# A change to a kernel

A Trainium2 kernel in Tile for eight cores. Each change is traced through the code before it is run; then its result is given, and at the end why.

## The inputs

From the reference program:

~~~python
kernel_name = 'mk_hybrid_d1_jaxref_r8_85cd35'
~~~

The reference program's inputs, by name, type and shape, before any split over the cores:

~~~text
L0_attn_a_x: bfloat16 [2, 2048, 128]
L0_attn_a_Wqkv: bfloat16 [384, 128]
L0_attn_a_Wproj: bfloat16 [128, 128]
L0_attn_a_bproj: bfloat16 [128]
L0_attn_b_W_pe: bfloat16 [8, 62]
L0_attn_b_b_pe: bfloat16 [62]
L0_attn_b_stt_energy: bfloat16 [1, 16, 1, 31]
L0_attn_b_W_fc: bfloat16 [128, 128]
L0_attn_b_gamma: bfloat16 [128]
L0_attn_b_beta: bfloat16 [128]
L0_ffn_ln_gamma: bfloat16 [128]
L0_ffn_ln_beta: bfloat16 [128]
L0_ffn_router_w: bfloat16 [8, 128]
L0_ffn_w12: bfloat16 [8, 1024, 128]
L0_ffn_w3: bfloat16 [8, 128, 512]
~~~

## The kernel

This version passes the check below. Parts that the changes do not touch are left out, as marked.

~~~python
from contextlib import ExitStack, contextmanager
import concourse.bass as bass
from concourse import mybir
from concourse.libnrt import PhysicalAddress, get_dma_mask_from_physical
from concourse.masks import make_identity
from concourse.replica_groups import logical_to_physical_core_id
BF = mybir.dt.bfloat16
F32 = mybir.dt.float32
I32 = mybir.dt.int32
U32 = mybir.dt.uint32
AF = mybir.ActivationFunctionType
ALU = mybir.AluOpType
AX = mybir.AxisListType
ET = mybir.EngineType
ALL = [list(range(8))]
NT = 4
# ... lines 17 to 23 left out
def kernel(tc, ins, outs):
    nc = tc.nc
    ins = {k: v[:] for k, v in ins.items()}
    V, S, G, T = nc.vector, nc.scalar, nc.gpsimd, nc.tensor
    def flat(ap):
        return ap.rearrange("p a b -> p (a b)")
    @contextmanager
    def after(*engines):
        with ExitStack() as st:
            for e in engines:
                prev = next((i for i in reversed(nc.cur_bb.bb.instructions) if i.engine == e), None)
                if prev is not None:
# ... lines 36 to 38 left out
    def ordered(*engines):
# ... lines 40 to 42 left out
        assert nc.cur_bb is bb
        traced = bb.bb.instructions
        start = next(k for k in reversed(range(len(traced))) if traced[k] is last) + 1
# ... lines 46 to 52 left out
    with (
        tc.sbuf_pool(name="const", bufs=1) as cp,
        tc.sbuf_pool(name="work", bufs=2) as wp,
        tc.sbuf_pool(name="one", bufs=1) as op,
        tc.tile_pool(name="dram", bufs=1, space=bass.MemoryType.DRAM) as dp,
        ExitStack() as psum,
    ):
        banks = [psum.enter_context(tc.psum_pool(name=f"bank{i}", bufs=1, reuse_waits="tile")) for i in range(8)]
        class Rot:
            def __init__(self, *idx):
                self.idx, self.k = idx, 0
            def tile(self, shape, dtype, name, tag=None):
                p = banks[self.idx[self.k % len(self.idx)]]
                self.k += 1
                return p.tile(shape, dtype, name=name, tag="bank")
# ... lines 68 to 81 left out
        eps = cp.tile([128, 3], F32, name="eps")
        for i, v in enumerate((1e-5, 1e-10, 1e-6)):
            V.memset(eps[:, i : i + 1], v)
# ... lines 85 to 88 left out
        G.affine_select(out=maskh[:], in_=maskh[:], pattern=[[-8, 16]], compare_op=ALU.is_ge, fill=0.0, base=0, channel_multiplier=1)
        G.affine_select(out=maskh[:], in_=maskh[:], pattern=[[8, 16]], compare_op=ALU.is_ge, fill=0.0, base=7, channel_multiplier=-1)
        mask8 = cp.tile([128, 16, 8], BF, name="mask8")
        G.tensor_copy(mask8[:], maskh[:].unsqueeze(2).broadcast_to([128, 16, 8]))
        pid = G.partition_id()
# ... lines 94 to 100 left out
        G.tensor_copy(q8[:], flat(i84[:]))
        pidf = cp.tile([128, 1], F32, name="pidf")
        G.tensor_copy(pidf[:], r8[:, bass.ds(pid, 1)])
        qf = cp.tile([128, 1], F32, name="qf")
        G.tensor_copy(qf[:], q8[:, bass.ds(pid, 1)])
        b4f = cp.tile([128, 1], F32, name="b4f")
        G.tensor_tensor(b4f[:], pidf[:], qf[:], ALU.subtract)
        b4e = cp.tile([128, 1], F32, name="b4e")
        G.tensor_scalar(b4e[:], b4f[:], 4.0, None, ALU.add)
# ... lines 110 to 113 left out
        G.tensor_tensor(sel_bt[:], sel_bt[:], ge4[:], ALU.mult)
        def stat_tiles(nm):
            return (
                op.tile([128, NT, 6], F32, name=nm + "st"),
                op.tile([128, NT, 2], F32, name=nm + "mv"),
                op.tile([128, NT], F32, name=nm + "rs"),
# ... lines 120 to 123 left out
        def rstd(s, mul, which, a=0, b=NT):
            S.activation(s[2][:, a:b], s[1][:, a:b, 1], AF.Abs_reciprocal_sqrt, bias=eps[:, which : which + 1], scale=mul)
        def preload(func, after):
            d = wp.tile([128, 1], F32, name="dummy")
            S.activation(d[:], after, func)
        def norm(out, xt, s, n, eng=None):
            (eng or V).tensor_scalar(out, xt, s[1][:, n, 0:1], s[2][:, n : n + 1], ALU.subtract, ALU.mult)
        def late_consts(c):
# ... lines 132 to 135 left out
            G.tensor_scalar(pm1f[:], pidf[:], -1.0, None, ALU.add)
            selp = c["selp"] = cp.tile([128, 2, 8], F32, name="selp")
            G.tensor_tensor(selp[:, 0], sel_lt[:], ge4[:], ALU.mult)
            G.tensor_scalar(selp[:, 1], r8[:], pm1f[:], None, ALU.is_lt)
            G.tensor_tensor(selp[:, 1], selp[:, 1], ge4[:], ALU.mult)
            c["par"] = par
            base_s = cp.tile([128, 1], F32, name="base_s")
            G.tensor_scalar(base_s[:], qf[:], 512.0, None, ALU.mult)
# ... lines 144 to 146 left out
            G.tensor_scalar(cntf[:], iu[:], base_s[:], None, ALU.add)
# ... lines 148 to 153 left out
            G.tensor_tensor(wblk[:], wpe_rep[:].unsqueeze(2).broadcast_to([128, 62, 16]), maskh[:].unsqueeze(1).broadcast_to([128, 62, 16]), ALU.mult)
            bpeh = cp.tile([1, 62], BF, name="bpeh")
            G.tensor_copy(bpeh[:, 31:62], bpe_row[:, 31:62])
            G.tensor_scalar(bpeh[:, 0:31], bpe_row[:, 0:31], 0.5, None, ALU.mult)
# ... lines 158 to 165 left out
            c["oall"] = op.tile([128, 8, 2, 256], BF, name="oall")
            c["cid"] = cp.tile([128, 544, 2], BF, name="cid")
            G.memset(c["cid"][:, 542:544, :], 0.0)
        def late_pieces(c):
            rcn = cp.tile([128, 5], F32, name="rcn")
            dg = c["dg"] = cp.tile([128, 5, 128], F32, name="dg")
            zer = cp.tile([128, 1024], BF, name="zer")
            def counts():
                V.reciprocal(rcn[:], c["cntf"][:])
                V.tensor_tensor(rcn[:, 0:1], rcn[:, 0:1], c["posm"][:], ALU.mult)
            def diag(*js):
                def f():
                    for j in js:
                        G.tensor_scalar(dg[:, j, :], identf[:], rcn[:, j : j + 1], None, ALU.mult)
                return f
            def zero():
                G.memset(zer[:], 0.0)
                nc.sync.dma_start(out=c["skew"][:].rearrange("n p c -> p n c"), in_=zer[:].unsqueeze(1).broadcast_to([128, NT, 1024]))
                nc.sync.dma_start(out=c["oall"][:].rearrange("p r a c -> p (r a c)").rearrange("p (u v) -> p u v", u=4), in_=zer[:].unsqueeze(1).broadcast_to([128, 4, 1024]))
            def one(i):
                return lambda: G.tensor_scalar(c["CW"][:, :, :, i, 8:9].rearrange("p a b c -> p (a b) c"), c["cwo"][:].unsqueeze(2), par[:, i : i + 1], None, ALU.mult)
            return {13: counts, 15: diag(0), 17: diag(1), 18: diag(2), 20: diag(3), 22: diag(4), 24: zero, 26: one(0), 28: one(1)}
# ... lines 188 to 196 left out
        with after(ET.SP):
# ... lines 198 to 203 left out
            nc.sync.dma_start(out=flat(stt_hk[:]), in_=ins["L0_attn_b_stt_energy"].rearrange("a h b k -> (a b) (h k)").broadcast_to([128, 496]))
            nc.sync.dma_start(out=gb_bc[:, 0, :], in_=ins["L0_attn_b_gamma"].unsqueeze(0).broadcast_to([128, 128]))
            nc.sync.dma_start(out=gb_bc[:, 1, :], in_=ins["L0_attn_b_beta"].unsqueeze(0).broadcast_to([128, 128]))
        W12 = cp.tile([128, 8, 8, 128], BF, name="W12")
        W3 = cp.tile([128, 8, 4, 128], BF, name="W3")
        kve = op.tile([128, 8, 9], F32, name="kve")
        x1 = op.tile([128, NT, 128], F32, name="x1")
        s1 = stat_tiles("m1")
        C = {}
        identf = cp.tile([128, 128], F32, name="identf")
        lngb = cp.tile([128, 2], F32, name="lngb")
        ebase = cp.tile([128, 4], F32, name="ebase")
        onesf = cp.tile([128, 128], F32, name="onesf")
        tri_s = cp.tile([128, 128], BF, name="tri_s")
        tri = cp.tile([128, 128], BF, name="tri")
        sel_lt = cp.tile([128, 8], F32, name="sel_lt")
        wpe_rep = cp.tile([128, 62], BF, name="wpe_rep")
        wfcT = cp.tile([128, 128], BF, name="wfcT")
        rtT = cp.tile([128, 8], BF, name="rtT")
        par = cp.tile([128, 2], F32, name="par")
        alt = cp.tile([1, 2, 128], BF, name="alt")
        def pool_consts():
            make_identity(nc, identf[:])
            G.tensor_copy(lngb[:], lngb_b[:])
            G.memset(onesf[:], 1.0)
            G.memset(ebase[:], 2.718281828459045)
# ... lines 230 to 236 stand in the diff
            xnT = op.tile([128, 512], BF, name="xnT")
            phik = op.tile([128, NT, 128], BF, name="phik")
            vx = op.tile([128, NT, 129], BF, name="vx")
            phiq = op.tile([128, 512], BF, name="phiq")
            w12m = cp.tile([128, 8, 128], BF, name="w12m")
            w3m = cp.tile([128, 4, 128], BF, name="w3m")
            wprojT = cp.tile([128, 128], BF, name="wprojT")
            kvm = op.tile([128, 16, 8], F32, name="kvm")
            kvs = op.tile([128, 9], F32, name="kvs")
            sa = stat_tiles("a")
            def phi_act(ps):
                e = wp.tile([128, 512], BF, name="phie", bufs=3)[:, 0 : ps.shape[1]]
                S.activation(e, ps, AF.Exp)
                return e
            def phi_dve(out, ps, e):
                V.tensor_scalar(e, e, 1.0, None, ALU.min)
                V.scalar_tensor_tensor(out, ps, 0.0, e, ALU.max, ALU.add)
            with ordered(*STRICT):
                preload(AF.Abs_reciprocal_sqrt, eps[:, 0:1])
                pt = pt_.tile([128, 1024], BF, name="pt", tag="t")
                for j in range(3):
                    T.transpose(pt[:, 128 * j : 128 * j + 128], wq_raw[:, j, :], ident[:])
                S.copy(flat(wqT[:]), pt[:, 0:384])
# ... lines 260 to 264 left out
                rstd(sa, 1.0, 0)
                preload(AF.Exp, sa[2][:, 0:1])
                ptx = [pt_.tile([128, 1024], BF, name=f"ptx{i}", tag="t") for i in range(2)]
# ... lines 268 to 271 left out
                S.copy(xnT[:, 256:512], ptx[1][:, 0:256])
                kps = [p_.tile([128, 2, 128], F32, name=f"kps{i}", tag="p") for i, p_ in enumerate((pp0, pp1))]
                for n in range(NT):
                    T.matmul(kps[n // 2][:, n % 2, :], xnT[:, 128 * n : 128 * n + 128], wqT[:, 1, :], start=True, stop=True)
                vps = pp0.tile([128, 512], F32, name="vps", tag="p")
                for n in range(NT):
                    T.matmul(vps[:, 128 * n : 128 * n + 128], xnT[:, 128 * n : 128 * n + 128], wqT[:, 2, :], start=True, stop=True)
                ek = [phi_act(flat(kps[i][:])) for i in range(2)]
                S.copy(vx[:, :, 0:128], vps[:].rearrange("p (n c) -> p n c", n=NT))
                for i in range(2):
                    phi_dve(phik[:, 2 * i : 2 * i + 2, :].rearrange("p n c -> p (n c)"), flat(kps[i][:]), ek[i])
                pt12 = pt_.tile([128, 1024], BF, name="pt12", tag="t")
                for e in range(8):
                    T.transpose(pt12[:, 128 * e : 128 * e + 128], w12_raw[:, e, :], ident[:])
                S.copy(flat(w12m[:]), pt12[:])
                qps = pp1.tile([128, 512], F32, name="qps", tag="p")
                T.matmul(qps[:], wqT[:, 0, :], xnT[:], start=True, stop=True)
                kvps = pp0.tile([128, 129], F32, name="kvps", tag="p")
                for n in range(NT):
                    T.matmul(kvps[:], phik[:, n, :], vx[:, n, :], start=(n == 0), stop=(n == NT - 1))
                V.tensor_tensor(kvm[:], kvps[:, 0:128].rearrange("p (h m) -> p h m", m=8), mask8[:], ALU.mult)
                V.tensor_copy(kvs[:, 8:9], kvps[:, 128:129])
                V.tensor_reduce(kvs[:, 0:8], kvm[:].rearrange("p h m -> p m h"), AX.X, ALU.add)
                eq = phi_act(qps[:])
                phi_dve(phiq[:], qps[:], eq)
                pt3 = pt_.tile([128, 1024], BF, name="pt3", tag="t")
# ... lines 298 to 300 left out
                S.copy(flat(w3m[:]), pt3[:, 0:512])
                S.copy(wprojT[:], pt3[:, 512:640])
                preload(AF.Abs_reciprocal_sqrt, eps[:, 0:1])
                prj = [p_.tile([128, 2, 128], F32, name=f"prj{i}", tag="prj") for i, p_ in enumerate((pj0, pj1))]
                for n in range(NT):
                    T.matmul(prj[n // 2][:, n % 2, :], ident[:], xb[:, n, :], start=(n % 2 == 0), stop=False, skip_group_check=True)
                for n in range(NT):
                    T.matmul(prj[n // 2][:, n % 2, :], ones[0:1, :], bproj_row[:], start=False, stop=False, skip_group_check=True)
                ptw = pt_.tile([128, 1024], BF, name="ptw", tag="t")
# ... lines 310 to 314 left out
                wrp = pp1.tile([128, 64], F32, name="wrp", tag="p")
                T.matmul(wrp[:, 0:62], flat(rep8[:]), wpe8[:], start=True, stop=True)
                for i in range(2):
                    T.matmul(wrp[:, 62 + i : 63 + i], alt[:, i, :], ones[0:1, 0:1], start=True, stop=True)
                S.copy(wfcT[:], ptw[:, 0:128])
                S.copy(rtT[:], ptw[:, 128:136])
                S.activation(wpe_rep[:, 0:31], wrp[:, 0:31], AF.Copy, scale=0.5)
                S.copy(wpe_rep[:, 31:62], wrp[:, 31:62])
                S.copy(par[:], wrp[:, 62:64])
            with tc.collective(replica_groups=ALL, shared_outs=[W12[:], W3[:], kve[:]], sems=6) as cc:
                s = cc.sems
                def send12(i):
                    cc.remote_dma_broadcast_einops(W12[:, :, 2 * i : 2 * i + 2, :], w12m[:, 2 * i : 2 * i + 2, :], remote_sem=s[i], repeat="R p e f -> S p R e f")
                send12(0)
                cc.remote_dma_broadcast_einops(kve[:], kvs[:], remote_sem=s[5], repeat="R p f -> S p R f")
                cc.remote_dma_broadcast_einops(W3[:], w3m[:], remote_sem=s[4], repeat="R p e f -> S p R e f")
                for i in range(1, 4):
                    send12(i)
                cc.wait_inc(s[5], 16, acquire=[kve[:]])
                with after(ET.Pool):
                    pool_consts()
                    late_consts(C)
                for i in range(4):
                    cc.wait_inc(s[i], 16, acquire=[W12[:, :, 2 * i : 2 * i + 2, :]])
                cc.wait_inc(s[4], 16, acquire=[W3[:]])
            def warm(n):
                jk = pt_.tile([128, 1024], BF, name="jk", tag="t")
                for _ in range(n):
                    T.transpose(jk[:, 0:128], ident[:], ident[:])
            with ordered(*STRICT):
                kvt = op.tile([128, 8, 9], F32, name="kvt")
                V.tensor_tensor(kvt[:], kve[:], sel_bt[:].unsqueeze(2).broadcast_to([128, 8, 9]), ALU.mult)
                kvsum = op.tile([128, 9], F32, name="kvsum")
                V.tensor_reduce(kvsum[:], kvt[:].rearrange("p r f -> p f r"), AX.X, ALU.add)
                KS = op.tile([128, 128], BF, name="KS")
                V.tensor_scalar(KS[:], flat(mask8[:]), kvsum[:, 8:9], None, ALU.mult)
                warm(14)
                KV = op.tile([128, 16, 8], BF, name="KV")
                V.tensor_tensor(KV[:], kvsum[:, 0:8].unsqueeze(1).broadcast_to([128, 16, 8]), mask8[:], ALU.mult)
                attT = op.tile([128, 512], BF, name="attT")
                dn, oo = [], []
                for i in range(2):
                    d_ = (pp0, pp1)[i].tile([128, 256], F32, name=f"dn{i}", tag="p")
                    T.matmul(d_[:], KS[:], phiq[:, 256 * i : 256 * i + 256], start=True, stop=True)
                    dn.append(d_)
                for i in range(2):
                    o_ = (pp0, pp1)[i].tile([128, 256], F32, name=f"oo{i}", tag="p")
                    T.matmul(o_[:], flat(KV[:]), phiq[:, 256 * i : 256 * i + 256], start=True, stop=True)
                    oo.append(o_)
                warm(6)
                for i in range(2):
                    cs_ = slice(256 * i, 256 * i + 256)
                    dq = wp.tile([128, 256], F32, name="dq")
                    S.activation(dq[:], dn[i][:], AF.Square, bias=eps[:, 2:3])
                    S.activation(dq[:], dq[:], AF.Abs_reciprocal_sqrt)
                    V.tensor_tensor(attT[:, cs_], oo[i][:], dq[:], ALU.mult)
                    for n in (2 * i, 2 * i + 1):
                        T.matmul(prj[i][:, n % 2, :], attT[:, 128 * n : 128 * n + 128], wprojT[:], start=False, stop=True, skip_group_check=True)
                warm(14)
                for n in range(NT):
                    V.bn_stats(s1[0][:, n, :], prj[n // 2][:, n % 2, :])
                for n in range(NT):
                    V.bn_aggr(s1[1][:, n, :], s1[0][:, n, :])
                rstd(s1, 1.0 + 1e-5, 1)
                preload(AF.Silu, s1[2][:, 0:1])
                xh1 = op.tile([128, NT, 128], F32, name="xh")
                def x1_copy(i):
# ... lines 382 to 451 stand in the diff
                idx = op.tile([128, NT, 2], F32, name="idx")
                oh = op.tile([128, 2, NT, 8], F32, name="oh")
                mask = op.tile([128, NT, 8], BF, name="mask")
                posl = op.tile([128, NT + 1, 8], F32, name="posl")
                cev = op.tile([128, 8, 8], F32, name=nm + "cev")
                d2 = op.tile([128, NT], F32, name="d2")
                sm = op.tile([128, NT], F32, name="sm")
                p12 = op.tile([128, 2, NT], F32, name="p12")
                gw = op.tile([128, 2, NT, 8], F32, name="gw")
                cm = op.tile([128, 8, 8], F32, name="cm")
                pre = op.tile([128, 8], F32, name="pre")
                kept = op.tile([128, NT, 8], F32, name="kept")
                def r_low():
# ... lines 465 to 475 stand in the diff
                    for n in range(NT):
                        V.max_index(sri[:, n, :], srt[:, n, :], lgs[:, n, :])
                    G.tensor_copy(idx[:], sri[:, :, 0:2])
                def r_onehot():
                    V.tensor_tensor(
                        oh[:].rearrange("p k n e -> p n k e"),
                        r8[:].unsqueeze(1).unsqueeze(1).broadcast_to([128, NT, 2, 8]),
                        idx[:].unsqueeze(3).broadcast_to([128, NT, 2, 8]),
                        ALU.is_equal,
# ... lines 485 to 490 stand in the diff
                        G.tensor_scalar(sm[:], d2[:], 1.0, 1e-12, ALU.add, ALU.add)
                    for n in range(NT):
                        T.matmul(cps[:, NT, :], ones[:], mask[:, n, :], start=(n == 0), stop=(n == NT - 1))
                    for n in range(NT):
                        a, b = divmod(n, 2)
                        for m in range(2 * a):
                            T.matmul(cps[:, n, :], ones[:], mask[:, m, :], start=(m == 0), stop=False)
# ... lines 498 to 504 stand in the diff
                        cc.wait_inc(rsem, 16, acquire=[cev[:]])
                def r_gate():
                    V.reciprocal(p12[:, 0], sm[:])
                    G.tensor_tensor(p12[:, 1], d2[:], p12[:, 0], ALU.mult)
                    G.tensor_tensor(gw[:], oh[:], p12[:].unsqueeze(3).broadcast_to([128, 2, NT, 8]), ALU.mult)
                    G.tensor_tensor(gate[:], gw[:, 0], gw[:, 1], ALU.add)
                def r_prefix():
                    G.tensor_tensor(cm[:], cev[:], sel_lt[:].unsqueeze(2).broadcast_to([128, 8, 8]), ALU.mult)
                    V.tensor_reduce(pre[:], cm[:].rearrange("p r e -> p e r"), AX.X, ALU.add)
                    V.tensor_scalar(pre[:], pre[:], -1.0, CAP - 0.5, ALU.mult, ALU.add)
                def r_kept():
# ... lines 516 to 571 stand in the diff
        xh2 = op.tile([128, NT, 128], F32, name="xh2")
        dg = C["dg"]
        pg, pu, pt_, pm = Rot(0, 1), Rot(2, 3), Rot(4, 5), Rot(6, 7)
        with ordered(*STRICT):
            ipss = []
            for h_ in range(2):
                ips = pt_.tile([128, 512], F32, name="ips", tag="m")
                w_ = 512 if h_ == 0 else 128
                T.matmul(ips[:, 0:w_], onesf[:], dg[:].rearrange("p a b -> p (a b)")[:, 512 * h_ : 512 * h_ + w_], start=True, stop=True)
                ipss.append(ips)
            for h_ in range(2):
                w_ = 512 if h_ == 0 else 128
                S.copy(invc[:, 512 * h_ : 512 * h_ + w_], ipss[h_][:, 0:w_])
            preload(AF.Tanh, sb[2][:, 2:3])
            def warm(n):
                jk = pg.tile([128, 1024], BF, name="jk")
                for _ in range(n):
                    T.transpose(jk[:, 0:128], ident[:], ident[:])
            warm(8)
            ybh = op.tile([128, NT, 128], BF, name="ybh")
            ybl = op.tile([128, NT, 128], BF, name="ybl")
            yb = op.tile([128, NT, 128], F32, name="yb")
            x2b = op.tile([128, NT, 128], F32, name="x2b")
            cs = pm.tile([128, 512], F32, name="cs", tag="m")
            for n in range(NT):
                norm(ybh[:, n, :], x2[:, n, :], sb, n)
                a, b = divmod(n, 2)
# ... lines 599 to 606 left out
            with tc.collective(replica_groups=ALL, shared_outs=[te[:]], sems=1) as cc:
                (rsem,) = cc.sems
                cc.remote_dma_broadcast_einops(te[:], tail[:], remote_sem=rsem, repeat="R p f -> S p R f")
                with after(ET.Pool):
                    norm(yb[:, 0, :], x2[:, 0, :], sb, 0, G)
                cc.wait_inc(rsem, 16, acquire=[te[:]])
            gps, dpss, ths, ens = [], [], {}, {}
            def bias_mm(n):
                gp = pg.tile([128, 496], F32, name="gp", tag="g")
                dps = pu.tile([128, 496], F32, name="dps", tag="u")
                T.matmul(gp[:], ones[0:1, :], brow[:, 31:62, :].rearrange("p k h -> p (k h)"), start=True, stop=False)
                T.matmul(dps[:], ones[0:1, :], brow[:, 0:31, :].rearrange("p k h -> p (k h)"), start=True, stop=False)
                gps.append(gp)
                dpss.append(dps)
# ... lines 621 to 626 left out
            V.tensor_tensor(jp[:], te[:, :, 29].unsqueeze(1).broadcast_to([128, 2, 8]), selp[:], ALU.mult)
            V.tensor_reduce(pre2[:], jp[:], AX.X, ALU.add)
            for n in range(NT):
                V.scalar_tensor_tensor(ciT[:, 128 * n : 128 * n + 128], cs[:, 128 * n : 128 * n + 128], pre2[:, 0:1], invc[:, 30 + 128 * n : 158 + 128 * n], ALU.add, ALU.mult)
            vpid = V.partition_id()
            prev = (vpid + 7) % 8
            V.scalar_tensor_tensor(cih[:], te[:, bass.ds(prev, 1), :].rearrange("p a f -> p (a f)"), pre2[:, 1:2], invc[:, 0:30], ALU.add, ALU.mult)
            cidf = cid[:].rearrange("p u i -> p (u i)")
            def windows_pe(hb):
                pw = pt_.tile([128, 8, 128], BF, name="pw", tag="t")
# ... lines 637 to 640 left out
            def windows_act(hb, pw):
                pwv = pw[:].rearrange("p b (i q d) -> p b i q d", i=2, q=8)
                for i in range(2):
                    S.activation(CW[:, 8 * hb : 8 * hb + 8, :, i, 0:8], pwv[:, :, i], AF.Copy, scale=par[:, i : i + 1])
# ... lines 645 to 654 left out
            def e_tanh(n):
                ths[n] = wp.tile([128, 496], BF, name="th")
                S.activation(ths[n][:], gps[n][:], AF.Tanh, scale=0.5)
            def e_mul(n):
                ens[n] = wp.tile([128, 31, 16], BF, name="en", bufs=3)
                V.scalar_tensor_tensor(ens[n][:].rearrange("p k h -> p (k h)"), ths[n][:], 1.0, dpss[n][:], ALU.add, ALU.mult)
            def e_add(n, eng):
                eng.tensor_tensor(ens[n][:], ens[n][:], sttk[:], ALU.add)
            mxs = {}
            def e_max(n):
                mxs[n] = wp.tile([128, 16], BF, name="mx")
                V.tensor_reduce(mxs[n][:], ens[n][:].rearrange("p k h -> p h k"), AX.X, ALU.max)
            def e_sub(n):
                V.tensor_tensor(ens[n][:], ens[n][:], mxs[n][:].unsqueeze(1).broadcast_to([128, 31, 16]), ALU.subtract)
            def e_exp(n):
                we = wp.tile([128, 31, 16], BF, name="we")
                S.activation(we[:].rearrange("p k h -> p (k h)"), ens[n][:].rearrange("p k h -> p (k h)"), AF.Exp)
# ... lines 672 to 674 left out
            def e_read(n):
                Bt = wp.tile([128, 1024], BF, name="Bt", bufs=4)
                with after(ET.SP):
                    nc.sync.dma_start(out=Bt[:], in_=skew[n])
                Bts.append(Bt)
# ... lines 680 to 718 left out
            for n in range(1, NT):
                norm(yb[:, n, :], x2[:, n, :], sb, n, G)
            G.tensor_tensor(ybl[:], yb[:], ybh[:], ALU.subtract)
            G.tensor_tensor(x2b[:], x2[:], gb_bc[:, 1:2, :].broadcast_to([128, NT, 128]), ALU.add)
            fcs = []
            for a in (0, 2):
                fc = (pg if a == 0 else pu).tile([128, 2, 128], F32, name="fc", tag="g")
                for n in (a, a + 1):
                    T.matmul(fc[:, n - a, :], ident[:], ybh[:, n, :], start=(n == a), stop=False, skip_group_check=True)
                    T.matmul(fc[:, n - a, :], ident[:], ybl[:, n, :], start=False, stop=False, skip_group_check=True)
                    fcs.append(fc[:, n - a, :])
            pt_ = Rot(4, 1, 3, 5)
            ats, pos, ptcs = {}, {}, {}
            pair = lambda a: slice(a, a + 2)
            def c_trans(n):
                Bv = Bts[n][:].rearrange("p (j q) -> p q j", q=8)
                ats[n] = []
                for i in range(2):
                    pa = pt_.tile([128, 4, 128], BF, name="pa", tag="t")
                    for q in range(4):
                        T.transpose(pa[:, q, :], Bv[:, 4 * i + q, :], ident[:])
                    at = wp.tile([128, 4, 128], BF, name=f"at{i}", bufs=3)
                    if i == 0:
                        S.copy(at[:], pa[:])
                    else:
                        V.tensor_copy(at[:], pa[:])
                    ats[n].append(at)
            def c_conv(n):
                at = ats[n]
                pos[n] = po = pm.tile([128, 8, 2, 9], F32, name="po", tag="m")
                for q in range(8):
                    for b in range(4):
                        T.matmul(po[32 * b : 32 * b + 32, q].rearrange("p i m -> p (i m)"), at[q // 4][:, q % 4, 32 * b : 32 * b + 32], CW[:, 4 * n + b, q].rearrange("p i m -> p (i m)"), start=True, stop=True, tile_position=(0, 32 * b))
            def c_norm(n):
                po = pos[n]
                rc = wp.tile([128, 8, 2], F32, name="rc")
                V.reciprocal(rc[:], po[:, :, :, 8])
                V.tensor_tensor(cv[:, n, :].rearrange("p (i q d) -> p q i d", i=2, q=8), po[:, :, :, 0:8], rc[:].unsqueeze(3).broadcast_to([128, 8, 2, 8]), ALU.mult)
            def c_ft(n):
                ptcs[n] = pt_.tile([128, 1024], BF, name="ptc", tag="t")
                T.transpose(ptcs[n][:, 0:128], cv[:, n, :], ident[:])
                S.copy(cvT[:, 128 * n : 128 * n + 128], ptcs[n][:, 0:128])
            def c_fm(n):
                a, b = divmod(n, 2)
                T.matmul(fcs[n], cvT[:, 256 * a + b : 256 * a + 256 : 2], wfcT[:], start=False, stop=True, skip_group_check=True)
            def c_stat(a):
# ... lines 765 to 768 left out
                rstd(sc, 1.0, 2, a, a + 2)
            def c_vg(a):
                for n in (a, a + 1):
                    V.scalar_tensor_tensor(vg[:, n, :], fcs[n], sc[1][:, n, 0:1], gb_bc[:, 0, :], ALU.subtract, ALU.mult)
            def c_x3(a):
                for n in (a, a + 1):
                    V.scalar_tensor_tensor(x3[:, n, :], vg[:, n, :], sc[2][:, n : n + 1], x2b[:, n, :], ALU.mult, ALU.add)
            def c_x3s(a):
                for n in (a, a + 1):
                    V.bn_stats(s2[0][:, n, :], x3[:, n, :])
                for n in (a, a + 1):
                    V.bn_aggr(s2[1][:, n, :], s2[0][:, n, :])
                rstd(s2, 1.0 + 1e-5, 1, a, a + 2)
            nbs = op.tile([128, 2, NT], F32, name="nbs")
            def neg_shift(i, st, a):
                V.scalar_tensor_tensor(nbs[:, i, a : a + 2], st[1][:, a : a + 2, 0], -1.0, st[2][:, a : a + 2], ALU.mult, ALU.mult)
            def c_t_act(a):
                neg_shift(0, sc, a)
                tt = op.tile([128, 2, 128], F32, name="tt")
                for n in (a, a + 1):
                    S.activation(tt[:, n - a, :], fcs[n], AF.Identity, bias=nbs[:, 0, n : n + 1], scale=sc[2][:, n : n + 1])
                G.tensor_tensor(tt[:], tt[:], gb_bc[:, 0:1, :].broadcast_to([128, 2, 128]), ALU.mult)
                G.tensor_tensor(x3[:, a : a + 2, :], tt[:], x2b[:, a : a + 2, :], ALU.add)
            def c_xh_act(a):
                neg_shift(1, s2, a)
                for n in (a, a + 1):
                    S.activation(xh2[:, n, :], x3[:, n, :], AF.Identity, bias=nbs[:, 1, n : n + 1], scale=s2[2][:, n : n + 1])
            def c_xh(a):
                for n in (a, a + 1):
                    norm(xh2[:, n, :], x3[:, n, :], s2, n)
            c_trans(0)
            windows_act(1, pw1)
            preload(AF.Abs_reciprocal_sqrt, eps[:, 0:1])
# ... lines 802 to 805 left out
            c_ft(0)
            c_conv(1)
            c_norm(1)
            c_trans(3)
            c_ft(1)
            c_conv(2)
            c_norm(2)
            c_fm(0)
            c_fm(1)
            c_conv(3)
            c_ft(2)
            c_norm(3)
            c_ft(3)
            c_stat(0)
            c_fm(2)
            c_fm(3)
            c_vg(0)
            c_x3(0)
            c_stat(2)
            c_x3s(0)
            c_vg(2)
# ... lines 827 to 841 stand in the diff
                node = arm.node_id_4
                def addr(r):
                    return PhysicalAddress.from_phys(logical_to_physical_core_id(base + r, node), node_id=node)
# ... lines 845 to 854 stand in the diff
~~~

## The check

Each version is built for the chip and then run in the instruction-level simulator with its race detector on. The run must end, and the outputs must be finite and agree with the reference within bounds. A version can fail by a data race, a semaphore race, a deadlock, NaN or inf, wrong values, a read of memory that it has not written, or a refusal by the build. The simulator fills memory that was never written with NaN and refuses most reads of bytes that still belong to an earlier tile. Tile gives a tile its slot at its first write; tiles of one tag take their slots in the order in which the code first writes them, while other ready work may be reordered; a deadlock over slots is found when the kernel is built.

## Change 1, to the kernel above

~~~diff
--- before.py
+++ after.py
@@ -230,7 +230,7 @@
             G.affine_select(out=tri[:], in_=ones[:], pattern=[[1, 128]], compare_op=ALU.is_ge, fill=0.0, base=0, channel_multiplier=-1)
             G.affine_select(out=tri_s[:], in_=ones[:], pattern=[[1, 128]], compare_op=ALU.is_ge, fill=0.0, base=-1, channel_multiplier=-1)
             G.tensor_scalar(sel_lt[:], r8[:], pidf[:], None, ALU.is_lt)
-        pp0, pp1, pj0, pj1, pt_ = Rot(0, 1), Rot(3, 4), Rot(2), Rot(5), Rot(6, 7)
+        pp0, pp1, pj0, pj1, pt_ = Rot(0, 1), Rot(2, 3), Rot(4), Rot(7), Rot(5, 6)
         if True:
             wqT = cp.tile([128, 3, 128], BF, name="wqT")
             xn = op.tile([128, NT, 128], BF, name="xn")
@@ -382,70 +382,67 @@
                     S.copy(x1[:, 2 * i : 2 * i + 2, :], prj[i][:])
                 for n in range(NT):
                     norm(xh1[:, n, :], prj[n // 2][:, n % 2, :], s1, n)
-        def moe(xh, nm, xin, done, hook=None, first=None, act_half=1):
-            pg, pu, pm = Rot(0, 1, 2), Rot(3, 4, 5), Rot(6, 7)
+        def moe(xh, nm, xin, done, hook=None, extra=None, p1_at=2):
+            pg, pu, pm = Rot(0, 1), Rot(2, 3, 4), Rot(5, 6, 7)
+            items = [(e, c, a) for es in ((0, 1), (6, 7)) for a in range(2) for e in es for c in range(4)]
+            items[16:16] = [(e, c, None) for e in range(2, 6) for c in range(4)]
+            unit, at = 0.0, []
+            for it in items:
+                at.append(unit)
+                unit += 1.0 if it[2] is None else 0.5
+            cols = lambda a: slice(0, 512) if a is None else slice(256 * a, 256 * a + 256)
+            tiles = lambda a: range(NT) if a is None else range(2 * a, 2 * a + 2)
             with ordered(*STRICT):
-                ptf = [pm.tile([128, 256], F32, name=f"ptf{i}", tag="m") for i in range(2)]
-                for n in range(NT):
-                    T.transpose(ptf[n // 2][:, 128 * (n % 2) : 128 * (n % 2) + 128], xh[:, n, :], identf[:])
+                ptf = []
                 xT = op.tile([128, 512], BF, name="xT")
                 xTb = op.tile([128, 512], F32, name="xTb")
                 xlo = op.tile([128, 512], BF, name="xlo")
-                for i in range(2):
-                    half = slice(256 * i, 256 * i + 256)
-                    if i == act_half:
-                        S.activation(xT[:, half], ptf[i][:], AF.Identity, bias=lngb[:, 1:2], scale=lngb[:, 0:1])
+                def prep(i):
+                    p = pm.tile([128, 256], F32, name=f"ptf{i}", tag="m")
+                    ptf.append(p)
+                    for n in tiles(i):
+                        T.transpose(p[:, 128 * (n % 2) : 128 * (n % 2) + 128], xh[:, n, :], identf[:])
+                    if i == 0:
+                        S.activation(xT[:, cols(i)], p[:], AF.Identity, bias=lngb[:, 1:2], scale=lngb[:, 0:1])
                     else:
-                        V.tensor_scalar(xT[:, half], ptf[i][:], lngb[:, 0:1], lngb[:, 1:2], ALU.mult, ALU.add)
-                if act_half == 0:
-                    preload(AF.Silu, xT[:, 0:1])
-                if first is not None:
-                    for i in range(2):
-                        first(i)
-                for i in range(2):
-                    G.tensor_scalar(xTb[:, 256 * i : 256 * i + 256], xT[:, 256 * i : 256 * i + 256], lngb[:, 1:2], None, ALU.subtract)
+                        V.tensor_scalar(xT[:, cols(i)], p[:], lngb[:, 0:1], lngb[:, 1:2], ALU.mult, ALU.add)
+                    G.tensor_scalar(xTb[:, cols(i)], xT[:, cols(i)], lngb[:, 1:2], None, ALU.subtract)
+                prep(0)
                 hs, ys, finished = {}, {}, []
                 gate = op.tile([128, NT, 8], F32, name="gate")
                 acc = op.tile([128, NT, 128], F32, name=nm + "acc")
-                def ffn1(k):
-                    e, c = divmod(k, 4)
+                def ffn1(j):
+                    e, c, a = items[j]
+                    t = cols(a)
+                    w = t.stop - t.start
                     g = pg.tile([128, 512], F32, name="g", tag="g")
-                    T.matmul(g[:], W12[:, c, e, :], xT[:], start=True, stop=True)
+                    T.matmul(g[:, 0:w], W12[:, c, e, :], xT[:, t], start=True, stop=True)
                     sg = wp.tile([128, 512], BF, name="sg", bufs=4)
-                    S.activation(sg[:], g[:], AF.Silu)
+                    S.activation(sg[:, 0:w], g[:, 0:w], AF.Silu)
                     u = pu.tile([128, 512], F32, name="u", tag="u")
-                    T.matmul(u[:], W12[:, 4 + c, e, :], xT[:], start=True, stop=True)
-                    if k in (1, 3, 5, 7):
-                        ub = wp.tile([128, 512], BF, name="ub")
-                        S.copy(ub[:], u[:])
-                        u = ub
-                    hs[k] = (sg, u)
-                def hmul(k):
-                    sg, u = hs[k]
-                    h = wp.tile([128, 512], BF, name="h", bufs=9)
-                    V.tensor_tensor(h[:], sg[:], u[:], ALU.mult)
-                    hs[k] = h
-                def ffn2(k):
-                    e, c = divmod(k, 4)
-                    if c == 0:
+                    T.matmul(u[:, 0:w], W12[:, 4 + c, e, :], xT[:, t], start=True, stop=True)
+                    hs[j] = sg[:, 0:w], u[:, 0:w]
+                def hmul(j):
+                    sg, u = hs[j]
+                    h = wp.tile([128, 512], BF, name="h", bufs=10)[:, 0 : u.shape[1]]
+                    V.tensor_tensor(h, sg, u, ALU.mult)
+                    hs[j] = h
+                def ffn2(j):
+                    e, c, a = items[j]
+                    if e not in ys:
                         ys[e] = pm.tile([128, NT, 128], F32, name="y", tag="m")
-                    y = ys[e]
-                    h = hs.pop(k)
-                    for n in range(NT):
-                        T.matmul(y[:, n, :], h[:, 128 * n : 128 * n + 128], W3[:, :, c, 16 * e : 16 * e + 16], start=(c == 0 and n == 0), stop=(c == 3), skip_group_check=True)
-                    if c == 3:
-                        finished.append(e)
-                yws = {}
+                    h = hs.pop(j)
+                    for i, n in enumerate(tiles(a)):
+                        T.matmul(ys[e][:, n, :], h[:, 128 * i : 128 * i + 128], W3[:, :, c, 16 * e : 16 * e + 16], start=(c == 0 and n == 0), stop=(c == 3), skip_group_check=True)
+                    if c == 3 and (e > 5 or a != 0):
+                        finished.append((e, a))
                 def evacuate(e, i):
-                    y = ys[e]
-                    if i == 0:
-                        yws[e] = wp.tile([128, NT, 128], F32, name="yw", bufs=3)
-                    for n in (2 * i, 2 * i + 1):
-                        S.activation(yws[e][:, n, :], y[:, n, :], AF.Copy, scale=gate[:, n, e : e + 1])
-                    if i == 1:
-                        G.tensor_tensor(acc[:], yws[e][:], (xin if e == 0 else acc)[:], ALU.add)
-                lg = pm.tile([128, NT, 8], F32, name="lg", tag="m")
-                cps = pm.tile([128, NT + 1, 8], F32, name="cps", tag="m")
+                    yw = wp.tile([128, 2, 128], F32, name="yw", bufs=4)
+                    for n in tiles(i):
+                        S.activation(yw[:, n % 2, :], ys[e][:, n, :], AF.Copy, scale=gate[:, n, e : e + 1])
+                    ac = acc[:, 2 * i : 2 * i + 2, :]
+                    G.tensor_tensor(ac, yw[:], xin[:, 2 * i : 2 * i + 2, :] if e == 0 else ac, ALU.add)
+                rps = {}
                 lgs = op.tile([128, NT, 8], F32, name="lgs")
                 srt = op.tile([128, NT, 8], F32, name="srt")
                 sri = op.tile([128, NT, 8], U32, name="sri")
@@ -465,11 +462,12 @@
                     for i in range(2):
                         V.scalar_tensor_tensor(xlo[:, 256 * i : 256 * i + 256], ptf[i][:], lngb[:, 0:1], xTb[:, 256 * i : 256 * i + 256], ALU.mult, ALU.subtract)
                 def r_logits():
+                    lg = rps["lg"]
                     for n in range(NT):
                         T.matmul(lg[:, n, :], xT[:, 128 * n : 128 * n + 128], rtT[:], start=True, stop=False)
                         T.matmul(lg[:, n, :], xlo[:, 128 * n : 128 * n + 128], rtT[:], start=False, stop=True)
                 def r_max():
-                    V.tensor_scalar(lgs[:], lg[:], -1e4, 1e4, ALU.max, ALU.min)
+                    V.tensor_scalar(lgs[:], rps["lg"][:], -1e4, 1e4, ALU.max, ALU.min)
                     for n in range(NT):
                         V.max(srt[:, n, :], lgs[:, n, :])
                 def r_index():
@@ -485,6 +483,7 @@
                     )
                     G.tensor_tensor(mask[:], oh[:, 0], oh[:, 1], ALU.add)
                 def r_count():
+                    cps = rps["cps"]
                     with after(ET.Pool):
                         G.tensor_tensor(d2[:], srt[:, :, 1], srt[:, :, 0], ALU.subtract)
                         G.tensor_tensor(d2[:], ebase[:], d2[:], ALU.pow)
@@ -498,7 +497,7 @@
                         T.matmul(cps[:, n, :], (tri if b else tri_s)[:], mask[:, 2 * a, :], start=(a == 0), stop=False)
                         T.matmul(cps[:, n, :], tri_s[:], mask[:, 2 * a + 1, :], start=False, stop=True)
                 def r_exchange():
-                    V.tensor_copy(posl[:], cps[:])
+                    V.tensor_copy(posl[:], rps["cps"][:])
                     with tc.collective(replica_groups=ALL, shared_outs=[cev[:]], sems=1) as cc:
                         (rsem,) = cc.sems
                         cc.remote_dma_broadcast_einops(cev[:], posl[:, NT, :], remote_sem=rsem, repeat="R p f -> S p R f")
@@ -516,56 +515,69 @@
                     V.tensor_tensor(kept[:], posl[:, 0:NT, :], pre[:].unsqueeze(1).broadcast_to([128, NT, 8]), ALU.is_lt)
                     G.tensor_tensor(gate[:], gate[:], kept[:], ALU.mult)
                 steps = {1: [r_low], 2: [r_logits], 3: [r_max], 4: [r_index], 5: [r_onehot], 6: [r_count], 7: [r_exchange], 8: [r_gate], 9: [r_prefix], 10: [r_kept]}
-                todo, k2, freed = [], 0, {-2: 0, -1: 0}
-                for k in range(32 + 4):
-                    if k < 32:
-                        ffn1(k)
-                    for f in steps.get(k, []):
-                        f()
-                    if 1 <= k <= 32:
-                        hmul(k - 1)
+                hook = dict(hook or {})
+                todo, k2, freed = [], 0, {-3: 2, -2: 4, -1: 8}
+                N = len(items)
+                for j in range(N + 10):
+                    if j < N:
+                        k = at[j]
+                        ffn1(j)
+                        for f in (extra or {}).get(j, []):
+                            f()
+                        if j == p1_at:
+                            prep(1)
+                            rps["lg"] = pm.tile([128, NT, 8], F32, name="lg", tag="m")
+                            rps["cps"] = pm.tile([128, NT + 1, 8], F32, name="cps", tag="m")
+                    else:
+                        k = 32 + 0.5 * (j - N)
+                    for t in [t for t in steps if t <= k]:
+                        for f in steps.pop(t):
+                            f()
+                    if 1 <= j <= N:
+                        hmul(j - 1)
                     if k >= 11:
-                        todo += [(e, i) for e in finished if e < 6 for i in range(2)]
-                        finished[:] = [e for e in finished if e >= 6]
-                        if k >= 32 and 6 in finished:
-                            finished.remove(6)
-                            yw = wp.tile([128, NT, 128], F32, name="yw", bufs=3)
-                            for n in (2, 3):
-                                S.activation(yw[:, n, :], ys[6][:, n, :], AF.Copy, scale=gate[:, n, 6:7])
-                            G.tensor_tensor(acc[:, 2:4, :], yw[:, 2:4, :], acc[:, 2:4, :], ALU.add)
-                            for n in (0, 1):
-                                V.scalar_tensor_tensor(acc[:, n, :], ys[6][:, n, :], gate[:, n, 6:7], acc[:, n, :], ALU.mult, ALU.add)
+                        while finished:
+                            e, a = finished.pop(0)
+                            if e < 6:
+                                todo += [(e, 0), (e, 1)]
+                            elif e == 7:
+                                assert not todo
+                                done(a, ys[7], acc, gate)
+                            elif a == 0:
+                                todo.append((6, 0))
+                            else:
+                                for n in tiles(1):
+                                    V.scalar_tensor_tensor(acc[:, n, :], ys[6][:, n, :], gate[:, n, 6:7], acc[:, n, :], ALU.mult, ALU.add)
                         for _ in range(2 if k < 13 else 1):
                             if todo:
                                 e, i = todo.pop(0)
                                 evacuate(e, i)
-                                if i == 1:
-                                    freed[e] = k + 2
+                                if i == 1 or e == 6:
+                                    freed[e] = k + 1.5
                     n2 = 0
-                    while k2 <= min(31, k - (3 if k < 28 else 4)) and (k2 % 4 or freed.get(k2 // 4 - 2, 99) <= k) and (n2 < 2 or k > 29):
+                    lag = 3 if k < 24 else 2
+                    while k2 < min(N, j) and at[k2] <= k - lag and (items[k2][0] in ys or freed.get(items[k2][0] - 3, 99) <= k) and (n2 < 2 or k > 29):
                         ffn2(k2)
                         k2 += 1
                         n2 += 1
-                    if hook and k in hook:
+                    for t in [t for t in hook if t <= k]:
                         with after(ET.Pool, ET.SP):
-                            hook[k]()
-                assert k2 == 32, k2
-                done(ys[7], acc, gate)
+                            hook.pop(t)()
+                assert k2 == N and not finished and not todo, k2
         x2 = op.tile([128, NT, 128], F32, name="x2")
         sb = stat_tiles("b")
-        def done1(y, acc, gate):
-            preload(AF.Abs_reciprocal_sqrt, eps[:, 0:1])
-            def add(n):
+        def done1(a, y, acc, gate):
+            if a:
+                preload(AF.Abs_reciprocal_sqrt, eps[:, 0:1])
+            for n in (2 * a, 2 * a + 1):
                 V.scalar_tensor_tensor(x2[:, n, :], y[:, n, :], gate[:, n, 7:8], acc[:, n, :], ALU.mult, ALU.add)
-            def bn(n):
+            for n in (2 * a, 2 * a + 1):
                 V.bn_stats(sb[0][:, n, :], x2[:, n, :])
-            def ag(n):
+            for n in (2 * a, 2 * a + 1):
                 V.bn_aggr(sb[1][:, n, :], sb[0][:, n, :])
-            for f, n in ((add, 0), (add, 1), (bn, 0), (add, 2), (bn, 1), (ag, 0), (add, 3), (ag, 1), (bn, 2), (bn, 3), (ag, 2), (ag, 3)):
-                f(n)
-                if f is ag and n % 2:
-                    rstd(sb, 1.0, 0, n - 1, n + 1)
-        moe(xh1, "m1", x1, done1, late_pieces(C), x1_copy)
+            if a:
+                rstd(sb, 1.0, 0)
+        moe(xh1, "m1", x1, done1, late_pieces(C), {1: [lambda: x1_copy(0), lambda: x1_copy(1)]}, p1_at=0)
         x3 = op.tile([128, NT, 128], F32, name="x3")
         s2 = stat_tiles("m2")
         tri2, selp, invc, wblk, brow, sttk, _, CW, skew, cid = (C[k] for k in ("tri2", "selp", "invc", "wblk", "brow", "sttk", "par", "CW", "skew", "cid"))
@@ -827,15 +839,17 @@
             c_x3(2)
             c_xh_act(0)
             c_x3s(2)
+            preload(AF.Silu, s2[2][:, 2:3])
+        def finish1():
             c_xh(2)
         ob = op.tile([128, NT, 128], BF, name="ob")
-        def done2(y, acc, gate):
-            for n in range(NT):
+        def done2(a, y, acc, gate):
+            for n in (2 * a, 2 * a + 1):
                 V.scalar_tensor_tensor(ob[:, n, :], y[:, n, :], gate[:, n, 7:8], acc[:, n, :], ALU.mult, ALU.add)
-        moe(xh2, "m2", x3, done2, act_half=0)
+        moe(xh2, "m2", x3, done2, None, {0: [finish1]})
         oall = C["oall"]
         of = outs[0][:].rearrange("b (r a p e) c -> p (b r) a (e c)", r=4, a=2, e=2)
-        with tc.collective(replica_groups=ALL, shared_outs=[oall[:]], sems=2) as cc:
+        with tc.collective(replica_groups=ALL, shared_outs=[oall[:]], sems=4) as cc:
             for arm in tc.SwitchCoreId([ET.Pool]):
                 rank = arm.logical % 8
                 base = arm.logical - rank
@@ -845,10 +859,14 @@
                 def mask(r):
                     return get_dma_mask_from_physical(addr(r).phys, addr(0).phys)
                 root = addr(0)
-                for a in range(2):
-                    cc.remote_dma(oall[:, rank, a], ob[:, 2 * a : 2 * a + 2, :].rearrange("p b c -> p (b c)"), remote_sem=cc.sems[a], pid=root.pnc, routing_id=root.rid, dma_engine_mask=mask(rank))
+                for a in range(2 if rank else 0):
+                    cc.remote_dma(oall[:, rank, a], ob[:, 2 * a : 2 * a + 2, :].rearrange("p b c -> p (b c)"), remote_sem=cc.sems[2 * a + rank // 4], pid=root.pnc, routing_id=root.rid, dma_engine_mask=mask(rank))
                 if rank == 0:
+                    cc.wait_entry_barrier(synchronizes=[])
                     for a in range(2):
-                        cc.wait_inc(cc.sems[a], sum(mask(r).bit_count() for r in range(8)), acquire=[oall[:, :, a]])
+                        for ranks in (range(1, 4), range(4, 8)):
+                            cc.wait_inc(cc.sems[2 * a + ranks[0] // 4], sum(mask(r).bit_count() for r in ranks), acquire=[oall[:, ranks[0] : ranks[-1] + 1, a]])
         for a in range(2):
-            (nc.sync, nc.scalar)[a].dma_start(out=of[:, :, a], in_=oall[:, :, a])
+            (nc.sync, nc.sync)[a].dma_start(out=of[:, 0, a], in_=flat(ob[:, 2 * a : 2 * a + 2, :]))
+            for r0, r1 in ((1, 4), (4, 8)):
+                (nc.sync, nc.scalar)[a and r0 == 4].dma_start(out=of[:, r0:r1, a], in_=oall[:, r0:r1, a])
~~~

### Trace

1. Hunks, in order.
 - Rots: kernel front end uses pp1 on banks 2,3, pj0 on 4, pj1 on 7, pt_ on 5,6.
 - `moe` head: pg 0,1; pu 2,3,4; pm 5,6,7. A list `items` splits experts 0,1,6,7 into token halves; `prep(i)` builds half of xT and xTb; tag h has 10 slots, yw is [128,2,128] with 4, ub goes.
 - Router steps: lg and cps come from `rps`.
 - Loop: fractional `k`, gates `freed`, `done(a, ...)` per half.
 - `done1`, `x1_copy` through `extra`; second half of `xh2` in `finish1`.
 - Final gather: four semaphores, rank 0 no longer sends, an entry barrier wait, output split by rank groups.

2. Front-end banks. The map 3,4→2,3; 2→4; 5→7; 6,7→5,6 is one-to-one, and each Rot keeps its length, so every sharing pattern there is unchanged. The question moves to the handover: prj0 is on bank 4 and prj1 on bank 7, both needed until `x1_copy`.

3. Handover in the first `moe`. pm gives ptf0 bank 5, and at j=0 (`p1_at=0`) ptf1 bank 6, lg bank 7, cps bank 5. lg is only first written in `r_logits`, t=2, which is j=4. The copies are at j=1 through `{1: [...]}`. pu gives u0 bank 2, u1 bank 3, u2 bank 4 at j=2, after `x1_copy(0)`. The ACT copies wait on nothing that TensorE does later than j=1, so no cycle. The norms that read prj are written before `moe` is called.

4. Router operands. With at[] = 0, 0.5, ..., 7.5, 8, ..., 23, 24, 24.5, ..., 31.5, N is 48. `r_low` runs at j=2 (k=1). Is `ptf[1]` there in the second `moe`, where `p1_at` is 2? `if j == p1_at` stands before the steps loop in the same trip, so `ptf` has two entries and xTb both halves. lg and cps enter `rps` there too, before j=4. Items 0 to 7 use only columns 0:256 of xT; items with a=1 begin at j=8, after `prep(1)`.

5. `finish1` writes xh2 tiles 2,3 at j=0 and `prep(1)` transposes them at j=2. `prep(0)` needs tiles 0,1, which `c_xh_act(0)` wrote. The added `preload(AF.Silu, s2[2][:, 2:3])` reads a column that `c_x3s(2)` filled through `rstd(s2, ..., a, a + 2)`.

6. y banks. After cps the pm rotation gives e0 bank 6, e1 7, e2 5, e3 6, e4 7, e5 5, e6 6, e7 7. e0 needs ptf1 finished: `r_low` at j=2, first ffn2 at j=6. e1 needs lg read: `r_max` at k=3; item 4 goes at j=10, k=5. e2 needs cps read in `r_exchange` at k=7; item 16 goes at k=11. The seeds 2, 4, 8 match these.

7. Loop by hand. Item m runs ffn2 at j=m+6 up to j=16 (item 10). j=17, k=9: items 11, 12, so e0 finishes. j=18: 13, 14. j=19, k=11: e0 evacuated both halves, freed[0]=12.5; items 15, 16. j=20: e1 evacuated, freed[1]=13.5. Gate is complete by then, since `r_kept` is t=10.
 Middle: e3 starts at k=15 against 12.5; e2 is evacuated at k=15 and 16, freed 17.5, and e5 starts at k=23. e4 starts at k=19 against 13.5. e3 is evacuated at 19 and 20; e4 at 23 and 24, freed[4]=25.5.
 Last: lag 2 at j=32 (k=24) gives items 29, 30; item 31 at j=34. e5 is evacuated at j=35 and 36. Items 32–35 at j=36–39; (6,0) is evacuated at j=40. Items 36–39 at j=40–43, with e7 starting at k=28 ≥ 25.5. j=44: todo is empty, so `assert not todo` holds and `done(0)` runs. Items 40–43 at j=44–47; j=48 adds e6's second half. Items 44–47 at j=48–51, `done(1)` at j=52, before the end at 57. The last assertion holds with k2=48.

8. h slots. At trip j, j products exist and the ffn2s of earlier trips have freed theirs: j=16 gives 16−10=6, j=17 gives 17−11=6, and later counts are lower. Ten slots suffice. u has three banks and is consumed one trip later; sg has four. ub's removal and the smaller yw outweigh the extra h slot in SBUF.

9. Split accumulation: does `start=(c == 0 and n == 0)` spoil the second half? It runs only in the a=0 item. The Trainium skill's page on PSUM says a first_mm matmul clears the bits of the whole bank, data kept, and a later matmul without it overwrites where the bit is clear. So n=1 at once, and n=2,3 many trips later, overwrite on c=0 and add on c=1..3. Nothing else owns the bank meanwhile, and the only start is already past. Numerically each half is the same sum.

10. Mid-group reads: `evacuate(6, 0)` and `done(0)` read columns 0,1 of a tile whose columns 2,3 are written later by TensorE. The reads are traced before those matmuls and on the same tile, so the same-bank accesses are ordered. The skill's PSUM page also allows a synchronised read mid-group.

11. acc: e0 writes each half from xin, later experts add to it, (6,1) updates tiles 2,3 at j=48 before `done(1)`. With todo empty at j=44, experts 1–5 have reached tiles 0,1 as well. `done1` fills all sb statistics by a=1, then `rstd(sb, 1.0, 0)` covers all four. Operands: `h`, `sg` and `u` are sliced access patterns with equal widths 256 or 512, one PSUM input, legal for VectorE. Hooks pop in order, all by k=28.

12. Gather. Ranks 1–3 increment sems[2a], ranks 4–7 sems[2a+1]; rank 0 waits for `sum(mask(r).bit_count() for r in ranks)` over exactly range(1,4) and range(4,8). Each wait needs every increment of its semaphore, so no partial sum can meet it. Acquired slices 1:4 and 4:8 match the later DMA reads. oall[:,0] is no longer read; of[:,0,a] is [128,256], as is `flat(ob[:, 2a:2a+2, :])`, BF to BF as oall was. `[a and r0 == 4]` indexes 0, False or True, so sync or scalar. Other cores read oall zero-filled by `zero`.

13. Rank 0 sends nothing, so would the collective's entry signals go unawaited there? `cc.wait_entry_barrier(synchronizes=[])` stands before its waits; other ranks send and meet the barrier through their sends. The helper's body is not printed and the Trainium skill does not say what it does; nothing printed shows a lost wait.

14. Weighing: schedule, slots, bits and counts all close. The riskiest new access is rank 0's read of oall[:, 1:8], closed by the `cc.wait_inc` with its two rank groups; the entry barrier is the residual doubt. The forecast is a pass.

Verdict before the run: it passes the check (chance of passing: 77 in 100).

### Result

The version passed the check.

## Why change 1 passed

A near version deadlocked:

~~~text
concourse.bass_interp.DeadlockException: Deadlock detected!
Tile cps_502 (needed by I-664, InstMatmult from kernel.py::491) is waiting for a slot of tag 'bank' of pool 'bank6' (bufs=1); all of that tag's slots are held by y_594.
If the tiles on a line above must be live at the same time, raise bufs= for their tag or give some of them another tag.
Core 0, ins I-665, InstMatmult from kernel.py::491 deadlocked waiting for instruction I-664, InstMatmult from kernel.py::491 to start in instruction I-665
Core 0, ins I-666, InstMatmult from kernel.py::491 deadlocked waiting for instruction I-665, InstMatmult from kernel.py::491 to start in instruction I-666
[cut]
~~~

From that version to this one (the hunks that bear on the fault; 4 others are left out):

~~~diff
--- before.py
+++ after.py
@@ -384,5 +384,5 @@
                     norm(xh1[:, n, :], prj[n // 2][:, n % 2, :], s1, n)
         def moe(xh, nm, xin, done, hook=None, extra=None, p1_at=2):
-            pg, pu, pm = Rot(0, 1, 2), Rot(3, 4, 5), Rot(6, 7)
+            pg, pu, pm = Rot(0, 1), Rot(2, 3, 4), Rot(5, 6, 7)
             items = [(e, c, a) for es in ((0, 1), (6, 7)) for a in range(2) for e in es for c in range(4)]
             items[16:16] = [(e, c, None) for e in range(2, 6) for c in range(4)]
@@ -443,6 +443,5 @@
                     ac = acc[:, 2 * i : 2 * i + 2, :]
                     G.tensor_tensor(ac, yw[:], xin[:, 2 * i : 2 * i + 2, :] if e == 0 else ac, ALU.add)
-                lg = pm.tile([128, NT, 8], F32, name="lg", tag="m")
-                cps = pm.tile([128, NT + 1, 8], F32, name="cps", tag="m")
+                rps = {}
                 lgs = op.tile([128, NT, 8], F32, name="lgs")
                 srt = op.tile([128, NT, 8], F32, name="srt")
@@ -516,5 +517,5 @@
                 steps = {1: [r_low], 2: [r_logits], 3: [r_max], 4: [r_index], 5: [r_onehot], 6: [r_count], 7: [r_exchange], 8: [r_gate], 9: [r_prefix], 10: [r_kept]}
                 hook = dict(hook or {})
-                todo, k2, freed = [], 0, {-2: 0, -1: 0}
+                todo, k2, freed = [], 0, {-3: 2, -2: 4, -1: 8}
                 N = len(items)
                 for j in range(N + 10):
@@ -526,4 +527,6 @@
                         if j == p1_at:
                             prep(1)
+                            rps["lg"] = pm.tile([128, NT, 8], F32, name="lg", tag="m")
+                            rps["cps"] = pm.tile([128, NT + 1, 8], F32, name="cps", tag="m")
                     else:
                         k = 32 + 0.5 * (j - N)
@@ -554,5 +557,5 @@
                     n2 = 0
                     lag = 3 if k < 24 else 2
-                    while k2 < min(N, j) and at[k2] <= k - lag and (items[k2][0] in ys or freed.get(items[k2][0] - 2, 99) <= k) and (n2 < 2 or k > 29):
+                    while k2 < min(N, j) and at[k2] <= k - lag and (items[k2][0] in ys or freed.get(items[k2][0] - 3, 99) <= k) and (n2 < 2 or k > 29):
                         ffn2(k2)
                         k2 += 1
~~~

The easiest place to break is the sharing of `pm` banks between the router tile `cps` and the expert outputs `y`. `cps` is first written in `r_count`, at k = 6. An expert's `y` is released only after its evacuation from k = 11 on, which needs `gate`, and `gate` needs `cps`.

In this version `pm` is `Rot(5, 6, 7)`, and `lg` and `cps` are taken right after `prep(1)`. The banks run ptf0 5, ptf1 6, lg 7, cps 5, then y of experts 0, 1, 2 on 6, 7, 5. The first `y` on bank 5 is expert 2's, first written at k = 11, after `V.tensor_copy(posl[:], rps["cps"][:])` at k = 7.

The near version had `Rot(6, 7)` and took both tiles before `prep(1)`: ptf0 6, lg 7, cps 6, ptf1 7, y0 6. Expert 0's `y` took bank 6 at k = 3, so `cps` found bank6 held by `y_594` (likely that tile), as the message says. The rule is from the message and the given Tile rule: a slot goes to the first write and stays held. By the code, either repair alone still lets a `y` precede `cps`: y1 at k = 5 (not run). The seeds 2, 4, 8 do not bind; the lag already gives k = 3, 5, 11.

On a chip. No chip run of this version is shown, and a pass in the simulator leaves that open.

The trace in hindsight. The forecast was right. Step 6 decided it: it lists the `pm` rotation and shows `cps` read at k=7 before expert 2's first matmul at k=11. Step 7 confirms that the later bank reuse follows each evacuation. Step 14 ranked rank 0's read of `oall` as riskiest, while the near run shows the `cps` slot was the tighter place. Step 13 rested on a guess about how the entry barrier is met; the pass settles that for the simulator.

To carry over. When a PSUM rotation changes or a tile is taken earlier or later in it, list which bank each tile gets and when each is first written, and check that no tile still awaited by a holder's release, as `cps` is for `y`, shares that holder's bank.
